# A change to a kernel

A Trainium2 kernel in raw Bass. Each change is traced through the code before it is run; then its result is given, and at the end why.

## The inputs

From the reference program:

~~~python
kernel_name = 'mk_gps_d1_gnn_r8_82fce6'
~~~

The reference program's inputs, by name, type and shape:

~~~text
x: float32 [6250, 256]
src: int32 [106250]
dst: int32 [106250]
edge_attr_16: float32 [106250, 16]
L0_gnn_W1: float32 [256, 256]
L0_gnn_att_src1: float32 [8, 32]
L0_gnn_att_dst1: float32 [8, 32]
L0_gnn_W_e1: float32 [16, 256]
L0_gnn_att_e1: float32 [8, 32]
L0_gnn_b1: float32 [256]
L0_gnn_W2: float32 [256, 256]
L0_gnn_att_src2: float32 [8, 32]
L0_gnn_att_dst2: float32 [8, 32]
L0_gnn_W_e2: float32 [16, 256]
L0_gnn_att_e2: float32 [8, 32]
L0_gnn_b2: float32 [256]
L0_mix_W_qkv: float32 [256, 768]
L0_mix_b_qkv: float32 [768]
L0_mix_W_out: float32 [256, 256]
L0_mix_b_out: float32 [256]
L0_ffn_router_w1: float32 [256, 128]
L0_ffn_router_b1: float32 [128]
L0_ffn_router_w2: float32 [128, 6]
L0_ffn_router_b2: float32 [6]
L0_ffn_expert_w1: float32 [6, 256, 256]
L0_ffn_expert_b1: float32 [6, 256]
L0_ffn_expert_w2: float32 [6, 256, 256]
L0_ffn_expert_b2: float32 [6, 256]
L0_ffn_expert_w3: float32 [6, 256, 256]
L0_ffn_expert_b3: float32 [6, 256]
~~~

## The kernel

This version passes the check below. Parts that the changes do not touch are left out, as marked.

~~~python
from contextlib import ExitStack
import numpy as np
import concourse.bass as bass
from concourse import mybir
F32 = mybir.dt.float32
BF16 = mybir.dt.bfloat16
I32 = mybir.dt.int32
U32 = mybir.dt.uint32
ALU = mybir.AluOpType
ACT = mybir.ActivationFunctionType
AX = mybir.AxisListType
P = 128
N = 6250
E = 106250
F = 256
H = 8
C = F // H
D_EDGE = 16
NEXP = 6
NB = 50
NP = NB * P
GT = P // H
NG = -(-E // (P * GT))
T = NG * GT
EP = T * P
ROW = F + 2 * H
NPC = 3 * H
TW = F + H + NPC // 2
L = 2 * T
NFIX = -(-T // P)
WIN = P + 1
# ... lines 32 to 49 left out
def build(nc, x, src_t, dst_t, dst_g, first_row, last_row, fix_t, fix_next, edge_b, W1, W2, att, we, cols, Wqkv, bqkv, Wout, rw1, rb1, rw2, rb2, ew1, eb1, ew2, eb2, ew3, eb3, out):
    with ExitStack() as top:
        def sb(name, shape, dt=F32, ctx=top):
            return ctx.enter_context(nc.sbuf_tensor(name, shape, dt))
        def pb(name, shape, ctx):
            return ctx.enter_context(nc.psum_tensor(name, shape, F32))
        def sem(name, ctx):
            return ctx.enter_context(nc.semaphore(name))
        table = [nc.dram_tensor(f"table{l}", (NP + l * NFIX * P, TW), F32).ap() for l in range(2)]
        node = nc.dram_tensor("node", (NP + NFIX * P, MW), F32).ap()
# ... lines 60 to 63 left out
        base = nc.dram_tensor("base", (NP, F), F32).ap()
        ident = sb("ident", [P, P])
        acc = sb("acc", [P, 2, NP])
# ... lines 67 to 70 left out
        parts = sb("parts", [P, T, 2, 2])
        src_sb = sb("src_sb", [P, T + GT], I32)
        rel = sb("rel", [P, T])
        islast = sb("islast", [P, T])
        first_sb = sb("first_sb", [1, T], I32)
        row_iota = sb("row_iota", [P, P])
# ... lines 77 to 95 left out
        colw = sb("colw", [P, NB, 2])
# ... lines 97 to 99 left out
        first(nc, sb, pb, sem, locals())
        for layer in range(2):
            edges(nc, sb, pb, sem, locals())
            if layer == 0:
                join(nc, sb, pb, sem, locals())
# ... lines 105 to 107 left out
        last_join(nc, sb, pb, sem, locals())
# ... lines 109 to 113 left out
        dispatch(nc, sb, pb, sem, locals())
        experts(nc, sb, pb, sem, locals())
def pieces_of(eng, row, high, rest):
    exact, parts = row[..., F + H:ROW], row[..., F + H:TW].bitcast(BF16)
# ... lines 118 to 125 left out
def first(nc, sb, pb, sem, v):
    ident, wext, wedge, gbias, cst = v["ident"], v["wext"], v["wedge"], v["gbias"], v["cst"]
    begins, ends_sep, ends_same = v["begins"], v["ends_sep"], v["ends_same"]
    src_sb, rel, islast = v["src_sb"], v["rel"], v["islast"]
    row_iota, hsel, wkq, bkq, vw, vwi = (v[k] for k in ("row_iota", "hsel", "wkq", "bkq", "vw", "vwi"))
    mvs, rstd, negm, colw, bvwk = v["mvs"], v["rstd"], v["negm"], v["colw"], v["bvwk"]
    x, table, turned_x, marks, rel_rows = v["x"], v["table"][0], v["turned_x"], v["marks"], v["rel_rows"]
    NGQ = NG // 4
    with ExitStack() as ctx:
        def tmp(name, shape, dt=F32):
            return sb("t_" + name, shape, dt, ctx)
# ... lines 137 to 151 left out
        cols = tmp("cols", [P, 8])
# ... lines 153 to 239 left out
        def _(pool):
            nc.gpsimd.iota(pcol[:], pattern=[[0, 1]], base=0, channel_multiplier=1).then_inc(s["iota"], 1)
            nc.gpsimd.iota(irow[:], pattern=[[1, P]], base=0, channel_multiplier=0).then_inc(s["iota"], 1)
            nc.gpsimd.iota(ihead[:].rearrange("p a (h c) -> p a h c", c=C), pattern=[[4, 2], [1, 4], [0, C]],
                           base=0, channel_multiplier=0).then_inc(s["iota"], 1)
            nc.gpsimd.iota(inode[:], pattern=[[P, NB]], base=0, channel_multiplier=1).then_inc(s["iota"], 1)
# ... lines 246 to 248 left out
            nc.gpsimd.memset(ones[:], 1.0).then_inc(s["iota"], 1)
            pool.wait_ge(s["iota"], 5)
# ... lines 251 to 262 left out
        def _(vec):
            def numbers():
                vec.wait_ge(s["iota"], 5)
# ... lines 266 to 290 left out
            def distances():
# ... lines 292 to 306 left out
                nc.vector.tensor_tensor(rel[:], dst_sb[:], first_b[:], ALU.subtract).then_inc(s["rel"], 1)
# ... lines 308 to 412 left out
        def _(act):
            act.dma_start(wext[:, :, 0, 0:F], v["W1"].rearrange("(a p) f -> p a f", p=P)).then_inc(s["w"], 16)
            act.dma_start(att1[:], v["att"][0:2].unsqueeze(0).broadcast_to((P, 2, F))).then_inc(s["w"], 16)
# ... lines 416 to 426 left out
            def rows(n):
# ... lines 428 to 430 left out
                for b in range(2):
                    op = nc.scalar.activation(row[:, n % RR, b, 0:ROW], ps_row[n % 2][b][:, 0:ROW], ACT.Copy)
# ... lines 433 to 446 left out
        def _(pe):
# ... lines 448 to 467 left out
            def distances():
                pe.wait_ge(s["rel"], 1)
                for b in range(NFIX):
                    m = min(P, T - b * P)
                    last = nc.tensor.transpose(late[b // 4][0:m, b % 4 * P:b % 4 * P + P], rel[:, b * P:b * P + m], ident[:])
# ... lines 473 to 481 left out
            def products():
# ... lines 483 to 489 left out
                for a in range(2):
                    for b in range(2):
                        last = nc.tensor.matmul(late[0][:, F + a:F + a + 1], wo[:, b, a * P:a * P + P], cols[:, 6 + b:7 + b],
# ... lines 493 to 505 left out
def edges(nc, sb, pb, sem, v):
    layer = v["layer"]
    ident, acc, ends = v["ident"], v["acc"], v["ends"]
    x, marks, turned_x, squares, base_rows = v["x"], v["marks"], v["turned_x"], v["squares"], v["base"]
    wkq, bkq, vw, vwi, kvw, bvwk = (v[k] for k in ("wkq", "bkq", "vw", "vwi", "kvw", "bvwk"))
    rstd, negm, colw, kx, ksums, qs = (v[k] for k in ("rstd", "negm", "colw", "kx", "ksums", "qs"))
# ... lines 512 to 518 stand in the diff
        idx = tmp("idx", [P, 2, GT], I32)
        rows = [tmp(f"rows{q}", [P, GT, TW]) for q in range(2)]
# ... lines 521 to 527 stand in the diff
        xT = tmp("xT", [P, 2, 2, P])
        xr = tmp("xr", [P, 2, F])
        if layer == 0:
            xc = tmp("xc", [P, F])
            kq = tmp("kq", [P, 2 * F])
            k2 = tmp("k2", [P, F])
            q2 = tmp("q2", [P, 2, F])
            q4 = tmp("q4", [P, F])
            k2r = tmp("k2r", [P, F])
            k4 = tmp("k4", [P, F])
            k2s = tmp("k2s", [P, 1])
            kcols = tmp("kcols", [P, NB, 4])
            inv = tmp("inv", [P, 2])
        else:
            q2 = tmp("q2", [P, 2, F])
# ... lines 543 to 551 left out
        less = tmp("less", [P, P])
        tot = tmp("tot", [P, P])
        prob = tmp("prob", [P, P])
        msg = tmp("msg", [P, RM, F])
        ps_al = pb(f"e{layer}_ps_al", [P, 512], ctx)
        ps_pr = [pb(f"e{layer}_ps_pr{q}", [P, 512], ctx) for q in range(2)]
# ... lines 558 to 564 stand in the diff
                 "mark0", "mark1", "x0", "x1", "xT0", "xT1")
        if layer == 0:
            names += ("kq", "kqc", "xc", "k2", "q2", "inv", "k2r", "kx", "cols", "qo0", "qo1")
        else:
            names += ("q20", "q21", "q2T", "q2c", "mix", "base", "bo0", "bo1", "kxs", "kxT", "kxc", "kv", "kvw")
        s = {n: sem(f"e{layer}_{n}", ctx) for n in names}
        s_on = sem(f"e{layer}_on", ctx)
# ... lines 572 to 574 left out
        def _(sp):
            def fetch(g, q, i):
                sp.wait_ge(s["scores"], g + 1)
                sp.dma_start(relb[:, q], v["rel_rows"][bass.ds(g * GT, GT), :].unsqueeze(0).broadcast_to((P, GT, P))
                             ).then_inc(s[f"rel{q}"], 16)
                sp.dma_start(eattr[:, q], v["edge_b"][:, bass.ds(g * 2, 2), :]).then_inc(s[f"eattr{q}"], 16)
            def fetch_marks(g, q):
                if not isinstance(g, int) or g >= 2:
                    sp.wait_ge(s["prob"], g - 1)
                sp.dma_start(mark[:, q], marks[bass.ds(g, 1)].rearrange("a k h e -> (a k h) e").rearrange("p (m e) -> p m e", m=2)
                             ).then_inc(s[f"mark{q}"], 16)
            def step(g, q, i):
                fetch(g, q, i)
                if not isinstance(g, int) or g >= 1:
                    fetch_marks(g - 1, 1 - q)
            for g in range(4):
                step(g, g % 2, g // 2)
                if g == 0:
                    sp.dma_start(dst_score[:], table[0:NP, F + H:TW].rearrange("(b p) f -> p b f", p=P)).then_inc(s["pieces"], 16)
            for i in range(2, NG // 2):
                for q in range(2):
                    step(2 * i + q, q, i)
            fetch_marks(NG - 1, 1)
        @block.gpsimd
        def _(pool):
            pool.sem_inc(s_on, 1)
            def gather(g, q):
                pool.wait_ge(s["idx"], g + 1)
                for k in range(GT):
                    pool.wait_ge(s["msg"], 16 * g + k + 1)
                    nc.gpsimd.indirect_dma_start(
                        out=rows[q][:, k, :], out_offset=None, in_=table[0:NP],
                        in_offset=bass.IndirectOffsetOnAxis(ap=idx[:, q, k:k + 1], axis=0)).then_inc(s[f"rows{q}"], 16)
            for i in range(0, NG // 2):
                for q in range(2):
# ... lines 610 to 622 stand in the diff
                    if g > 0:
                        vec.wait_ge(s["part"], 3 * g)
                elif r == 1:
                    vec.wait_ge(s["scores"], g + 2)
                else:
                    vec.wait_ge(s["part"], 3 * g + r - 1)
                for far, number in enumerate((v["pcolf"], v["pfar"])):
                    op = nc.vector.tensor_scalar(hotT[:, r % 2, far], relb[:, q, 4 * r:4 * r + 4, :], number[:, 0:1], None,
                                                 ALU.is_equal)
                op.then_inc(s["hotT"], 1)
# ... lines 633 to 641 stand in the diff
                nc.vector.tensor_copy(idx[:, q, :], src_sb[:, bass.ds(g * GT, GT)]).then_inc(s["idx"], 1)
            def leaky(g, q, i, more=True):
                vec.wait_ge(s[f"rows{q}"], 256 * i + 256)
                if more:
                    indices(g + 2, q)
                vec.wait_ge(s["scores"], g + 3)
# ... lines 648 to 659 left out
            def less_highest(g, q):
# ... lines 661 to 663 left out
                nc.vector.tensor_copy(ends[:, bass.ds(g, 1), :, 0:1].rearrange("p a b c -> p (a b c)"), seg[:, 0:P:P - 1])
            def running(g, q):
                vec.wait_ge(s["ex"], g + 2)
                nc.vector.tensor_tensor_scan(run[q], mark[:, q, 1, 0:P], ex[q],
                                             0.0, ALU.mult, ALU.add)
                vec.drain()
            def whole(g, q):
                nc.vector.tensor_tensor_scan(tot[:, ::-1], mark[:, q, 0, 1:P + 1][:, ::-1], run[q][:, ::-1], -BIG, ALU.add, ALU.max)
                vec.drain()
                nc.vector.tensor_copy(ends[:, bass.ds(g, 1), :, 1:2].rearrange("p a b c -> p (a b c)"), tot[:, 0:P:P - 1])
                nc.vector.tensor_single_scalar(run[q], tot[:], 1e-16, ALU.add)
                vec.drain()
            def inverse(q):
                nc.vector.reciprocal(seg[:], run[q])
                vec.drain()
            def probability(g, q):
                if not isinstance(g, int) or g > 0:
                    vec.wait_ge(s["probT"], g)
# ... lines 682 to 687 stand in the diff
                nc.vector.tensor_single_scalar(k2s[:], k2s[:], EPS_DIV, ALU.add)
                vec.drain()
                nc.vector.reciprocal(inv[:, 0:1], k2s[:])
                vec.drain()
                nc.vector.tensor_tensor(inv[:, 1:2], inv[:, 0:1], rstd[:, bass.ds(g, 1)], ALU.mult).then_inc(s["inv"], 1)
            def keys_sums():
                vec.wait_ge(s["cols"], NB + 1)
                nc.vector.tensor_reduce(ksums[:, 0:4], kcols[:].rearrange("p g c -> p c g"), AX.X, ALU.add)
            def mixed(g, q, i):
                vec.wait_ge(s["mix"], g + 1)
                vec.wait_ge(s[f"x{q}"], 16 * i + 16)
                if not isinstance(g, int) or g >= 2:
                    vec.wait_ge(s[f"bo{q}"], 16 * i)
                nc.vector.tensor_tensor(base[:, q], ps_b[:, 0:F], xr[:, q], ALU.add)
                vec.drain()
                nc.vector.scalar_tensor_tensor(base[:, q], ps_b[:, F:2 * F], qs[:, 3, bass.ds(g, 1)], base[:, q],
                                               ALU.mult, ALU.add).then_inc(s["base"], 1)
# ... lines 705 to 721 left out
                                                        ALU.mult, ALU.add)
                op.then_inc(s["kvw"], 1)
            def step(g, q, i, softmax=True, ahead=True):
                n, p = g + 1, 1 - q
# ... lines 726 to 742 stand in the diff
                        highest(n, p, i if p == 1 else i + 1)
                    if softmax and k == 8:
                        less_highest(n, p)
                    if softmax and k == 10:
                        running(n, p)
                    if softmax and k == 11:
                        whole(n, p)
                    if softmax and k == 12:
                        inverse(p)
                        probability(n, p)
            vec.sem_inc(s["msg"], 32)
            vec.wait_ge(s_on, 1)
            for c in range(2):
                nc.vector.tensor_copy(iota[c], row_iota[:])
            vec.drain()
            indices(0, 0)
            indices(1, 1)
            if layer == 0:
# ... lines 761 to 768 stand in the diff
            less_highest(0, 0)
            running(0, 0)
            whole(0, 0)
            inverse(0)
            probability(0, 0)
            for r in range(4):
                turned_hots(1, 1, r, 0)
            if layer == 1:
                key_values()
            for i in range(0, NG // 2 - 1):
                step(2 * i, 0, i)
                step(2 * i + 1, 1, i)
            step(NG - 2, 0, NG // 2 - 1, ahead=False)
            step(NG - 1, 1, NG // 2 - 1, softmax=False, ahead=False)
            if layer == 0:
                keys_sums()
        @block.scalar
        def _(act):
            first = [act.alloc_register(f"e{layer}_act{k}") for k in range(GT)]
# ... lines 788 to 799 stand in the diff
                    if layer == 0:
                        act.wait_ge(s["xc"], g)
                act.dma_start(xT[:, q], turned_x[bass.ds(i, 1), :, :, q * P:q * P + P].rearrange("a p b n -> (a p) b n")
                             ).then_inc(s[f"xT{q}"], 16)
                act.dma_start(xr[:, q], x[bass.ds(g * P, P), :]).then_inc(s[f"x{q}"], 16)
                if layer == 1:
                    act.dma_start(q2[:, q], squares[bass.ds(g * P, P), :]).then_inc(s[f"q2{q}"], 16)
            def store_block(g, q):
                if layer == 0:
                    act.wait_ge(s["q2"], g + 1)
                    act.dma_start(squares[bass.ds(g * P, P), :], q2[:, q]).then_inc(s[f"qo{q}"], 16)
                else:
                    act.wait_ge(s["base"], g + 2)
                    act.dma_start(base_rows[bass.ds(g * P, P), :], base[:, q]).then_inc(s[f"bo{q}"], 16)
            def rows_centred(g, q, i):
                act.wait_ge(s[f"x{q}"], 16 * i + 16)
                act.wait_ge(s["kx"], g + 1)
                nc.scalar.activation(xc[:], xr[:, q], ACT.Identity, bias=negm[:, bass.ds(g, 1)]).then_inc(s["xc"], 1)
            def columns(g):
                act.wait_ge(s["kx"], g + 2)
                nc.scalar.activation(kcols[:, bass.ds(g, 1), :].rearrange("p a b -> p (a b)"), ps_a[:, 0:4], ACT.Copy
                                     ).then_inc(s["cols"], 1)
            def block_squares(g, q, i):
                act.wait_ge(s["kqc"], g + 1)
                nc.scalar.activation(k2[:], kq[:, F:2 * F], ACT.Square, accum_out=k2s[:]).then_inc(s["k2"], 1)
                if not isinstance(g, int) or g >= 2:
                    act.wait_ge(s[f"qo{q}"], 16 * i)
                nc.scalar.activation(q2[:, q], kq[:, 0:F], ACT.Square, accum_out=qs[:, 0, bass.ds(g, 1)]).then_inc(s["q2"], 1)
                act.wait_ge(s["q2"], g + 1)
                nc.scalar.activation(q4[:], q2[:, q], ACT.Square, accum_out=qs[:, 1, bass.ds(g, 1)])
            def keys_scaled(g):
                act.wait_ge(s["inv"], g + 1)
                nc.scalar.activation(k2r[:], k2[:], ACT.Copy, scale=inv[:, 1:2])
                nc.scalar.activation(k4[:], k2[:], ACT.Square, scale=inv[:, 0:1]).then_inc(s["k2r"], 1)
            def squares_turned(g):
                act.wait_ge(s["q2T"], g + 1)
                nc.scalar.activation(q2T[:], ps_a[:, 0:2 * P].rearrange("p (a n) -> p a n", a=2), ACT.Copy).then_inc(s["q2c"], 1)
            def step(g, q, i, softmax=True):
                act.reg_load(first, first_sb[0:1, bass.ds(g * GT, GT)])
# ... lines 839 to 866 stand in the diff
            fetch_block(0, 0, 0)
            if layer == 1:
                act.wait_ge(s["kxT"], 1)
                nc.scalar.activation(kxT[:], ps_a[:].rearrange("p (b c) -> p b c", b=2), ACT.Copy).then_inc(s["kxc"], 1)
            exps(0, 0)
            step(0, 0, 0)
            step(1, 1, 0)
            for i in range(1, NG // 2 - 2):
                step(2 * i, 0, i)
# ... lines 876 to 885 stand in the diff
        def _(pe):
            at_block = [pe.alloc_register(f"e{layer}_pe{k}") for k in range(GT)]
            def scores(g, q, r, i):
                if r == 0:
                    if not isinstance(g, int) or g > 0:
                        pe.wait_ge(s["less"], g)
                    pe.wait_ge(s["pieces"], 16)
                    pe.wait_ge(s[f"eattr{q}"], 16 * i + 16)
                    for a in range(2):
                        nc.tensor.matmul(parts_al[:, H * a:H * a + H, 0:H], eattr[:, q, a, :],
                                         wedge[:, layer], start=(a == 0), stop=False,
                                         skip_group_check=True)
                    pe.reg_load(at_block, v["block_sb"][0:1, bass.ds(g * GT, GT)])
                pe.wait_ge(s["hotT"], 4 * g + r + 1)
                for k in range(4):
                    m = 4 * r + k
                    b = pe.snap(at_block[m], min_val=0, max_val=N // P)
                    for far in range(2):
                        op = nc.tensor.matmul(parts_al[:, m, :], hotT[:, r % 2, far, k, :],
                                              pieces[:, bass.ds(b + far, 1), :].rearrange("p a c -> p (a c)"), start=False,
                                              stop=(r == 3 and k == 3 and far == 1), skip_group_check=True)
                op.then_inc(s["scores" if r == 3 else "part"], 1)
            def turn_alpha(g):
                pe.wait_ge(s["leaky"], g + 1)
                nc.tensor.transpose(turned_al, lr[:], ident[:]).then_inc(s["turned"], 1)
# ... lines 911 to 932 stand in the diff
                    nc.tensor.matmul(ps_a[:, a:a + 1], k2r[:, a * P:a * P + P], colw[:, bass.ds(g, 1), 0:1].rearrange("p a b -> p (a b)"),
                                     start=(a == 0), stop=True, skip_group_check=True)
                    op = nc.tensor.matmul(ps_a[:, 2 + a:3 + a], k4[:, a * P:a * P + P],
                                          colw[:, bass.ds(g, 1), 1:2].rearrange("p a b -> p (a b)"),
                                          start=False, stop=True, skip_group_check=True)
                op.then_inc(s["kx"], 1)
            def turn_squares(g, q, i):
                pe.wait_ge(s[f"q2{q}"], 16 * i + 16)
                pe.wait_ge(s["q2c"], g + 1)
                for a in range(2):
                    op = nc.tensor.transpose(ps_a[:, a * P:a * P + P], q2[:, q, a * P:a * P + P], ident[:])
                op.then_inc(s["q2T"], 1)
            def mix(g, q, i):
# ... lines 946 to 948 left out
                for a in range(2):
                    nc.tensor.matmul(ps_b[:, 0:F], xT[:, q, a, :], vwi[:, a, :], start=(a == 0), stop=(a == 1),
                                     skip_group_check=True)
                for a in range(2):
                    op = nc.tensor.matmul(ps_b[:, F:2 * F], q2T[:, a, :], kvw[:, a, :], start=(a == 0), stop=(a == 1),
                                          skip_group_check=True)
                op.then_inc(s["mix"], 1)
            def step(g, q, i, softmax=True, ahead=True):
# ... lines 957 to 982 stand in the diff
                pe.wait_ge(s["xc"], 1)
                for a in range(2):
                    op = nc.tensor.matmul(ps_b[:, a * F:a * F + F], ident[:], xc[:], start=(a == 0), stop=False, skip_group_check=True)
                op.then_inc(s["kx"], 1)
            else:
                pe.sem_inc(s["q2c"], 1)
                pe.sem_inc(s["base"], 1)
                pe.wait_ge(s["kxs"], 1)
                for b in range(2):
                    for a in range(2):
                        op = nc.tensor.transpose(ps_a[:, b * F + a * P:b * F + a * P + P], kxs[:, a, b * P:b * P + P], ident[:])
# ... lines 994 to 996 left out
            if layer == 1:
# ... lines 998 to 1005 left out
            if layer == 1:
                pe.wait_ge(s["kvw"], 1)
            step(0, 0, 0)
            step(1, 1, 0)
            for i in range(1, NG // 2 - 1):
                step(2 * i, 0, i)
                step(2 * i + 1, 1, i)
            step(NG - 2, 0, NG // 2 - 1, ahead=False)
            step(NG - 1, 1, NG // 2 - 1, softmax=False, ahead=False)
def join(nc, sb, pb, sem, v):
    acc, ends, parts = v["acc"], v["ends"], v["parts"]
# ... lines 1017 to 1020 left out
    with ExitStack() as ctx:
        def tmp(name, shape, dt=F32):
            return sb(f"j_{name}", shape, dt, ctx)
# ... lines 1024 to 1027 left out
        ex, weight = fwd, mx
# ... lines 1029 to 1031 left out
        total = tmp("total", [P, 2, T])
# ... lines 1033 to 1040 left out
        ps = [pb(f"j_{q}", [P, 512], ctx) for q in range(4)]
        ps_row = [[pb(f"j_row{q}{k}", [P, 512], ctx) for k in range(2)] for q in range(2)]
        names = ("pick", "picked", "less", "ex", "weight", "inv", "spread", "taken", "total", "hT", "row", "rowc",
# ... lines 1044 to 1049 left out
        def _(sp):
            def store(n, q):
                sp.wait_ge(s["split"], n + 1)
                sp.dma_start(result[bass.ds(n * CH, CH), 0:TW].rearrange("(b p) f -> p b f", p=P), row[:, q]
# ... lines 1054 to 1059 left out
        def _(pool):
# ... lines 1061 to 1069 left out
            nc.gpsimd.tensor_tensor(ksums[:, 4:6], ksums[:, 2:4], cst[:, 1:2].broadcast_to((P, 2)), ALU.pow)
# ... lines 1071 to 1081 left out
        def _(pe):
# ... lines 1083 to 1102 left out
            pe.sem_inc(s["row"], 2)
# ... lines 1104 to 1110 left out
            def spreads(half):
                for f in range(4):
                    pe.wait_ge(s["taken" if half else "picked"], f + 1 if half else f + 5)
# ... lines 1114 to 1121 left out
            for half in range(2):
                for f in range(2):
                    pe.wait_ge(s["taken"], 4 + 2 * half + f + 1)
# ... lines 1125 to 1127 left out
            for f in range(NFIX):
# ... lines 1129 to 1131 left out
                slot, k = divmod(f % 4, 2)
# ... lines 1133 to 1140 left out
        def _(act):
# ... lines 1142 to 1166 left out
            act.sem_inc(s["on"], 1)
            act.sem_inc(s["rowc"], 2)
# ... lines 1169 to 1174 left out
            nc.scalar.activation(ex[:], top[:], ACT.Exp).then_inc(s["ex"], 1)
# ... lines 1176 to 1178 left out
            for h in range(2):
                act.wait_ge(s["total"], h + 1)
                op = nc.scalar.activation(fixT[:, h, :], total[:, h, :], ACT.Relu, bias=gbias[:, 0, h:h + 1])
            op.then_inc(s["fixT"], 1)
            for f in range(NFIX):
                n = min(P, T - f * P)
                slot, k = divmod(f % 4, 2)
                act.wait_ge(s["fix"], f + 1)
                nc.scalar.activation(fix[0:n, f, 0:ROW], ps_row[slot][k][0:n, 0:ROW], ACT.Copy).then_inc(s["fixc"], 1)
        @block.vector
        def _(vec):
# ... lines 1190 to 1196 left out
            vec.wait_ge(s["ex"], 1)
# ... lines 1198 to 1206 left out
            for half in range(2):
                for f in range(4):
                    vec.wait_ge(s["spread"], 4 * half + f + 1)
                    nc.vector.tensor_tensor(
                        a[:, f * Q:f * Q + Q].rearrange("p (t e) -> p t e", e=2),
                        ps[f][:, 0:Q].rearrange("p (t e) -> p t e", e=2),
                        parts[:, f * Q // 2:f * Q // 2 + Q // 2, half, :], ALU.mult).then_inc(s["taken"], 1)
# ... lines 1214 to 1216 left out
            for half in range(2):
# ... lines 1218 to 1221 left out
                op.then_inc(s["total"], 1)
# ... lines 1223 to 1227 left out
def last_join(nc, sb, pb, sem, v):
    acc, ends, parts, fix, node, base = v["acc"], v["ends"], v["parts"], v["fix"], v["node"], v["base"]
    ident, hsel, gbias, row_iota, cst, logits = v["ident"], v["hsel"], v["gbias"], v["row_iota"], v["cst"], v["logits"]
# ... lines 1231 to 1240 left out
    with ExitStack() as ctx:
        def tmp(name, shape, dt=F32):
            return sb(f"l_{name}", shape, dt, ctx)
# ... lines 1244 to 1247 left out
        ex, weight, inv = fwd, mx, sm[:, 0:T]
        a = tmp("a", [P, L])
        b = tmp("b", [P, 2, L])
        total = a[:].rearrange("p (h t) -> p h t", h=2)
# ... lines 1252 to 1260 left out
        at = tmp("at", [P, 3, NFIX])
# ... lines 1262 to 1270 left out
        ps = [pb(f"l_{q}", [P, 512], ctx) for q in range(4)]
# ... lines 1272 to 1313 left out
        def _(pool):
# ... lines 1315 to 1328 left out
            for m in range(NS):
# ... lines 1330 to 1336 left out
                nc.gpsimd.tensor_tensor(rows[:, :, 0:F], rows[:, :, 0:F], rows[:, :, F:2 * F], ALU.add).then_inc(s["sum"], 1)
# ... lines 1338 to 1341 left out
        def _(pe):
# ... lines 1343 to 1351 left out
            def spread(j):
                if j < 4:
                    pe.wait_ge(s["picked"], 8)
                else:
                    pe.wait_ge(s["taken"], j - 3)
# ... lines 1357 to 1401 left out
            def logit(m):
# ... lines 1403 to 1405 left out
                if kind == "fix":
                    pe.wait_ge(s["total"], 1)
                for k in range(blocks):
                    at = (2 * c + k) * NEXP
                    op = nc.tensor.matmul((ps_l if kind == "row" else ps[1])[0:n, at:at + NEXP], rhT[:, m % 2, k * P:k * P + n], rw2[:], start=True, stop=True,
                                          skip_group_check=True)
                op.then_inc(s["lg"], 1)
            def replace():
                pe.wait_ge(s["scaled"], 1)
                pe.wait_ge(s["total"], 1)
# ... lines 1416 to 1440 left out
        def _(act):
# ... lines 1442 to 1444 left out
            act.dma_start(rb2[:], v["rb2"].rearrange("(a f) -> a f", a=1).broadcast_to((P, NEXP))).then_inc(s["small"], 16)
# ... lines 1446 to 1460 left out
            def rows(m):
# ... lines 1462 to 1466 left out
                nc.scalar.activation(place(m)[:, :, 0:F], ps_row[0:n, 0:blocks * F].rearrange("p (k f) -> p k f", k=blocks),
                                     ACT.Copy).then_inc(s["rowc"], 1)
# ... lines 1469 to 1487 left out
            for m in range(NS + 4):
# ... lines 1489 to 1492 left out
                if m == 0:
                    act.wait_ge(s["less"], 1)
                    nc.scalar.activation(ex[:], top[:], ACT.Exp).then_inc(s["ex"], 1)
                if m == AT - 2:
                    act.wait_ge(s["total"], 1)
# ... lines 1498 to 1507 left out
        def _(vec):
# ... lines 1509 to 1529 left out
            def weights():
                vec.wait_ge(s["picked"], 8)
                vec.wait_ge(s["ex"], 1)
# ... lines 1533 to 1543 left out
            def products(half):
                for f in range(4):
                    j = 4 * half + f
                    vec.wait_ge(s["spread"], j + 1)
                    nc.vector.tensor_tensor(
                        a[:, f * Q:f * Q + Q].rearrange("p (t e) -> p t e", e=2),
                        ps[j % 4][:, 0:Q].rearrange("p (t e) -> p t e", e=2),
                        parts[:, f * Q // 2:f * Q // 2 + Q // 2, half, :], ALU.mult).then_inc(s["taken"], 1)
# ... lines 1552 to 1555 left out
            def whole():
                for j in range(8, 12):
# ... lines 1558 to 1561 left out
                    op.then_inc(s["taken"], 1)
                vec.wait_ge(s["taken"], 12)
                vec.sem_inc(s["total"], 1)
# ... lines 1565 to 1575 left out
            def moments(m):
                n, blocks = lanes(m)
                vec.wait_ge(s["sum"], m + 1)
# ... lines 1579 to 1630 left out
def dispatch(nc, sb, pb, sem, v):
    row_iota, logits, node, fix, fix_put = v["row_iota"], v["logits"], v["node"], v["fix"], v["fix_put"]
    who, owner = v["who"], v["owner"]
    RING = 3
    NQ = -(-NR // 4)
    with ExitStack() as ctx:
        def tmp(name, shape, dt=F32):
            return sb("d_" + name, shape, dt, ctx)
# ... lines 1639 to 1664 left out
        iota = tmp("iota", [P, P], BF16)
# ... lines 1666 to 1677 left out
        s_iota, s_less, s_ex, s_gap, s_e, s_sel, s_ps, s_hot, s_scaled, s_used, s_who, s_weight, s_stored, s_in, s_put = (
            sem("d_" + n, ctx) for n in ("iota", "less", "ex", "gap", "e", "sel", "ps", "hot", "scaled", "used", "who",
# ... lines 1680 to 1693 left out
        def _(pool):
            nc.gpsimd.iota(pcol[:], pattern=[[0, 1]], base=0, channel_multiplier=1).then_inc(s_iota, 1)
            nc.gpsimd.iota(nodei[:], pattern=[[P, NB]], base=1, channel_multiplier=1).then_inc(s_iota, 1)
            nc.gpsimd.iota(it[:], pattern=[[TH, 2], [1, TH]], base=0, channel_multiplier=0).then_inc(s_iota, 1)
# ... lines 1698 to 1743 left out
        def _(vec):
# ... lines 1745 to 1843 left out
            for c in range(NQ):
                n, q, at = of_chunk(c), c % RING, 4 * c
# ... lines 1846 to 1851 left out
                nc.vector.tensor_tensor(
                    lane[:, q, 0:2 * n, :], iota[:].unsqueeze(1).broadcast_to((P, 2 * n, P)),
                    halff[:, 0, at:at + n, :].rearrange("p b j -> p (b j)").unsqueeze(2).broadcast_to((P, 2 * n, P)),
                    ALU.is_equal).then_inc(s_hot, 1)
# ... lines 1856 to 1874 left out
def experts(nc, sb, pb, sem, v):
# ... lines 1876 to 1880 left out
    with ExitStack() as ctx:
        def tmp(name, shape, dt=F32):
            return sb("x_" + name, shape, dt, ctx)
# ... lines 1884 to 1946 left out
        def _(act):
            regs = [act.alloc_register(f"x_act{k}") for k in range(RY)]
            act.sem_inc(s["ytc"], 2)
            act.sem_inc(s["h1c"], 2)
# ... lines 1951 to 1969 left out
        def _(vec):
            regs = [vec.alloc_register(f"x_vec{k}") for k in range(RY + 3)]
            def weights(k, e):
                nc.vector.tensor_copy(w[:, k % 2].rearrange("p m a f -> p m (a f)"),
                                      ew[:, 0:2, bass.ds(e, 1)].rearrange("p m e a f -> p m (e a f)")).then_inc(s["w"], 1)
# ... lines 1975 to 2007 left out
            vec.sem_inc(s["h2c"], 2)
            vec.sem_inc(s["oc"], 2)
# ... lines 2010 to 2016 left out
        def _(pe):
# ... lines 2018 to 2063 left out
            pe.sem_inc(s["h1"], 2)
            pe.sem_inc(s["h2"], 2)
            pe.sem_inc(s["o"], 1)
# ... lines 2067 to 2108 left out
~~~

## The check

Each version is built for the chip and then run in the instruction-level simulator with its race detector on. The run must end, and the outputs must be finite and agree with the reference within bounds. A version can fail by a data race, a semaphore race, a deadlock, NaN or inf, wrong values, a read of memory that it has not written, or a refusal by the build. The simulator fills memory that was never written with NaN and refuses most reads of bytes that still belong to an earlier tile.

## Change 1, to the kernel above

~~~diff
--- before.py
+++ after.py
@@ -512,7 +512,8 @@
     parts, src_sb, rel, islast = v["parts"], v["src_sb"], v["rel"], v["islast"]
     first_sb, row_iota, wedge = v["first_sb"], v["row_iota"], v["wedge"]
     table = v["table"][layer]
-    RM = 8
+    RM = 14
+    RH = 5
     with ExitStack() as ctx:
         def tmp(name, shape, dt=F32):
             return sb(f"e{layer}_{name}", shape, dt, ctx)
@@ -521,7 +522,7 @@
         dst_score = tmp("dst_score", [P, NB, NPC // 2])
         pieces = dst_score[:].bitcast(BF16)
         eattr = tmp("eattr", [P, 2, 2, P])
-        hot = tmp("hot", [P, 2, GT, WIN])
+        hot = tmp("hot", [P, RH, 4, P])
         hotT = tmp("hotT", [P, 2, 2, 4, P], BF16)
         relb = tmp("relb", [P, 2, GT, P], BF16)
         mark = tmp("mark", [P, 2, 2, WIN], BF16)
@@ -558,7 +559,7 @@
         parts_al = ps_al[:, 0:NPC * GT].rearrange("p (k x) -> p k x", k=GT)
         turned_al = ps_al[:, NPC * GT:NPC * GT + P]
         run, ex, iota = ([ps[:, P * c:P * c + P] for ps in ps_pr] for c in (0, 1, 3))
-        ps_sum = [pb(f"e{layer}_ps_sum{q}", [P, 2, F], ctx) for q in range(3)]
+        ps_sum = [pb(f"e{layer}_ps_sum{q}", [P, 2, 2, P], ctx) for q in range(3)]
         ps_a, ps_b = (pb(f"e{layer}_ps_{n}", [P, 512], ctx) for n in "ab")
         names = ("idx", "rows0", "rows1", "pieces", "eattr0", "eattr1", "rel0", "rel1", "hotT", "part",
                  "scores", "leaky", "turned", "less", "ex", "prob", "probT", "msg", "sum", "window", "taken",
@@ -610,13 +611,13 @@
                     gather(2 * i + q, q)
         @block.vector
         def _(vec):
-            def one_hots(g, q, r, c):
-                if g > 1:
-                    vec.wait_ge(s["sum"], 16 * g + 4 * r - 12)
-                if r == 3:
-                    nc.vector.tensor_copy(hot[:, q, :, P:P + 1], islast[:, bass.ds(g * GT, GT)].unsqueeze(2))
-                nc.vector.tensor_tensor(hot[:, q, 4 * r:4 * r + 4, 0:P], iota[c].unsqueeze(1).broadcast_to((P, 4, P)),
-                                        rel[:, bass.ds(g * GT + 4 * r, 4)].unsqueeze(2).broadcast_to((P, 4, P)), ALU.is_equal)
+            def one_hots(g, r, c):
+                slot = (4 * g + r) % RH
+                if 4 * g + r >= RH:
+                    vec.wait_ge(s["sum"], 8 * g + 2 * r)
+                nc.vector.tensor_copy(hot[:, slot, :, P - 1:P], islast[:, bass.ds(g * GT + 4 * r, 4)].unsqueeze(2))
+                nc.vector.tensor_tensor(hot[:, slot, :, 0:P - 1], iota[c][:, 0:P - 1].unsqueeze(1).broadcast_to((P, 4, P - 1)),
+                                        rel[:, bass.ds(g * GT + 4 * r, 4)].unsqueeze(2).broadcast_to((P, 4, P - 1)), ALU.is_equal)
             def turned_hots(g, q, r, i):
                 if r == 0:
                     vec.wait_ge(s[f"rel{q}"], 16 * i + 16)
@@ -633,9 +634,10 @@
             def message(g, q, k):
                 if k == 0:
                     vec.wait_ge(s["probT"], g + 1)
-                vec.wait_ge(s["sum"], 16 * g + 16 + k - RM + 1)
+                if k % 2 == 0:
+                    vec.wait_ge(s["sum"], 8 * g + k // 2 + 9 - RM // 2)
                 nc.vector.tensor_tensor(
-                    msg[:, k % RM, :].rearrange("p (h c) -> p h c", c=C),
+                    msg[:, (16 * g + k) % RM, :].rearrange("p (h c) -> p h c", c=C),
                     rows[q][:, k, 0:F].rearrange("p (h c) -> p h c", c=C),
                     ps_pr[q][:, H * k:H * k + H].unsqueeze(2).broadcast_to((P, H, C)), ALU.mult).then_inc(s["msg"], 1)
             def indices(g, q):
@@ -682,6 +684,8 @@
                 nc.vector.tensor_tensor(prob[:], ex[q], seg[:], ALU.mult).then_inc(s["prob"], 1)
             def keys_centred(g):
                 vec.wait_ge(s["kq"], g + 1)
+                if g > 0:
+                    vec.wait_ge(s["q2"], g)
                 nc.vector.tensor_tensor(kq[:], ps_a[:], bkq[:], ALU.add).then_inc(s["kqc"], 1)
             def keys_scales(g):
                 vec.wait_ge(s["k2"], g + 1)
@@ -726,17 +730,19 @@
                 block_too = not isinstance(g, int) or g < NB
                 for k in range(GT):
                     message(g, q, k)
-                    if block_too and layer == 0:
-                        if k == 10:
-                            keys_centred(g)
-                        if k == 15:
-                            keys_scales(g)
-                    if block_too and layer == 1 and k == 15:
-                        mixed(g, q, i)
-                    if softmax and k in (1, 5, 9, 14):
-                        one_hots(n, p, {1: 0, 5: 1, 9: 2, 14: 3}[k], q)
-                    if ahead and k in (3, 6, 13, 15):
-                        turned_hots(g + 2, q, {3: 0, 6: 1, 13: 2, 15: 3}[k], i + 1)
+                    if layer == 0 and 0 < g <= NB:
+                        if k == 5:
+                            keys_centred(g - 1)
+                        if k == 13:
+                            keys_scales(g - 1)
+                    if layer == 1 and k == 2 and 0 < g <= NB:
+                        mixed(g - 1, p, (g - 1) // 2)
+                    if k in (1, 5, 9):
+                        one_hots(g, {1: 1, 5: 2, 9: 3}[k], q)
+                    if softmax and k == 13:
+                        one_hots(n, 0, q)
+                    if ahead and k in (3, 6, 14, 15):
+                        turned_hots(g + 2, q, {3: 0, 6: 1, 14: 2, 15: 3}[k], i + 1)
                     if softmax and k == 4:
                         leaky(n, p, i if p == 1 else i + 1, more=ahead)
                     if softmax and k == 7:
@@ -761,8 +767,8 @@
                 nc.vector.memset(xc[:], 0.0).then_inc(s["xc"], 1)
             else:
                 scales()
+            one_hots(0, 0, 1)
             for r in range(4):
-                one_hots(0, 0, r, 1)
                 turned_hots(0, 0, r, 0)
             leaky(0, 0, 0)
             highest(0, 0, 0)
@@ -788,12 +794,15 @@
             def exps(g, q):
                 act.wait_ge(s["less"], g + 1)
                 nc.scalar.activation(ex[q], less[:], ACT.Exp).then_inc(s["ex"], 1)
-            def window(g, q, k, at):
-                act.wait_ge(s["window"], 16 * g + k + 1)
-                act.wait_ge(s["sum"], 16 * g + 16 + k + 1)
-                nc.scalar.activation(acc[:, :, bass.ds(at[k], P)], ps_sum[(k + q) % 3][:, :, 0:P], ACT.Copy).then_inc(s["window"], 1)
-                nc.scalar.activation(parts[:, bass.ds(g * GT + k, 1)].rearrange("p t a b -> p (t a) b"),
-                                     ps_sum[(k + q) % 3][:, :, 0:P + 1:P], ACT.Copy).then_inc(s["taken"], 1)
+            def windows(g, k, at):
+                pair = 8 * g + k // 2
+                act.wait_ge(s["sum"], pair + 9)
+                for e in range(2):
+                    act.wait_ge(s["window"], 16 * g + k + e + 1)
+                    nc.scalar.activation(acc[:, :, bass.ds(at[k + e], P)], ps_sum[pair % 3][:, e], ACT.Copy).then_inc(s["window"], 1)
+                nc.scalar.activation(parts[:, bass.ds(g * GT + k, 2)].rearrange("p t a b -> p (t a) b"),
+                                     ps_sum[pair % 3][:].rearrange("p t a n -> p (t a) n")[:, :, 0:P:P - 1], ACT.Copy
+                                     ).then_inc(s["taken"], 1)
             def fetch_block(g, q, i):
                 if not isinstance(g, int) or g >= 2:
                     act.wait_ge(s["kq" if layer == 0 else "base"], g - 1 if layer == 0 else g)
@@ -839,28 +848,28 @@
                 at = [act.snap(first[k], min_val=0, max_val=N) for k in range(GT)]
                 block_too = not isinstance(g, int) or g < NB
                 for k in range(GT):
-                    window(g, q, k, at)
-                    if layer == 0 and (not isinstance(g, int) or 0 < g <= NB):
-                        if k == 1:
+                    if k % 2 == 0:
+                        windows(g, k, at)
+                    if layer == 0:
+                        if k == 5 and 0 < g <= NB:
+                            block_squares(g - 1, 1 - q, (g - 1) // 2)
+                        if k == 7 and 0 < g <= NB:
+                            store_block(g - 1, 1 - q)
+                        if k == 9 and 1 < g <= NB + 1:
+                            columns(g - 2)
+                        if k == 11 and 0 < g <= NB:
+                            rows_centred(g - 1, 1 - q, (g - 1) // 2)
+                        if k == 15 and 0 < g <= NB:
                             keys_scaled(g - 1)
-                        if k == 5:
-                            columns(g - 1)
-                    if block_too and layer == 0:
-                        if k == 8:
-                            rows_centred(g, q, i)
-                        if k == 11:
-                            block_squares(g, q, i)
-                    if block_too and layer == 1 and k == 4:
-                        squares_turned(g)
-                    if block_too and k == 6:
-                        if not isinstance(g, int) or g + 1 < NB:
-                            fetch_block(g + 1, 1 - q, i + q)
-                    if layer == 0 and k == 3 and (not isinstance(g, int) or 0 < g <= NB):
-                        store_block(g - 1, 1 - q)
-                    if softmax and k == 5:
+                    else:
+                        if k == 4 and block_too:
+                            squares_turned(g)
+                        if k == 5 and 0 < g <= NB:
+                            store_block(g - 1, 1 - q)
+                    if k == 12 and g + 1 < NB:
+                        fetch_block(g + 1, 1 - q, i + q)
+                    if softmax and k == 3:
                         exps(g + 1, 1 - q)
-                    if k == 3 and layer == 1 and (not isinstance(g, int) or 0 < g <= NB):
-                        store_block(g - 1, 1 - q)
             act.sem_inc(s["window"], 1)
             act.sem_inc(s["taken"], 3)
             act.sem_inc(s["ex"], 1)
@@ -876,10 +885,10 @@
                 step(2 * i + 1, 1, i)
             for g in range(NG - 4, NG - 1):
                 step(g, g % 2, g // 2)
+            step(NG - 1, 1, NG // 2 - 1, softmax=False)
             if layer == 0:
                 act.wait_ge(s["kx"], NB + 1)
                 nc.scalar.activation(kx[:], ps_b[:].rearrange("p (a f) -> p a f", a=2), ACT.Copy)
-            step(NG - 1, 1, NG // 2 - 1, softmax=False)
             for q in range(2):
                 act.wait_ge(s[("qo" if layer == 0 else "bo") + str(q)], 16 * NB // 2)
         @block.tensor
@@ -911,22 +920,28 @@
             def turn_prob(g, q):
                 pe.wait_ge(s["prob"], g + 1)
                 nc.tensor.transpose(ps_pr[q][:, 0:P], prob[:], ident[:]).then_inc(s["probT"], 1)
-            def total(g, q, k):
-                pe.wait_ge(s["msg"], 16 * g + 32 + k + 1)
-                pe.wait_ge(s["taken"], 16 * g + k + (2 if q == 0 and k < 2 else 1))
-                for a in range(2):
-                    op = nc.tensor.matmul(ps_sum[(k + q) % 3][:, a, 0:WIN], msg[:, k % RM, a * P:a * P + P], hot[:, q, k, :],
-                                          start=(a == 0), stop=True, skip_group_check=True)
+            def totals(g, k):
+                pair = 8 * g + k // 2
+                pe.wait_ge(s["msg"], 16 * g + 32 + k + 2)
+                pe.wait_ge(s["taken"], pair + 1)
+                for e in range(2):
+                    for a in range(2):
+                        op = nc.tensor.matmul(ps_sum[pair % 3][:, e, a], msg[:, (16 * g + k + e) % RM, a * P:a * P + P],
+                                              hot[:, (4 * g + k // 4) % RH, (k + e) % 4], start=(e == 0 and a == 0), stop=True,
+                                              skip_group_check=True)
                 op.then_inc(s["sum"], 1)
             def keys(g, q, i):
                 pe.wait_ge(s[f"xT{q}"], 16 * i + 16)
-                pe.wait_ge(s["cols"], g + 1)
+                if g > 0:
+                    pe.wait_ge(s["kqc"], g)
+                    pe.wait_ge(s["cols"], g)
                 for a in range(2):
                     op = nc.tensor.matmul(ps_a[:], xT[:, q, a, :], wkq[:, a, :], start=(a == 0), stop=(a == 1))
                 op.then_inc(s["kq"], 1)
             def key_sums(g):
                 pe.wait_ge(s["xc"], g + 2)
                 pe.wait_ge(s["k2r"], g + 1)
+                pe.wait_ge(s["kqc"], min(g + 2, NB))
                 for a in range(2):
                     nc.tensor.matmul(ps_b[:, a * F:a * F + F], k2r[:, a * P:a * P + P], xc[:], start=False, stop=False,
                                      skip_group_check=True)
@@ -957,26 +972,28 @@
                 n, p, m, j = g + 1, 1 - q, g + 2, i + 1
                 block_too = not isinstance(g, int) or g < NB
                 for k in range(GT):
-                    total(g, q, k)
-                    if layer == 0 and k == 4 and (not isinstance(g, int) or 0 < g <= NB):
-                        key_sums(g - 1)
-                    if block_too and layer == 0 and k == 8:
-                        keys(g, q, i)
-                    if block_too and layer == 1:
+                    if k % 2 == 1:
+                        totals(g, k - 1)
+                    if layer == 0:
+                        if k == 5 and 1 < g <= NB + 1:
+                            key_sums(g - 2)
+                        if k == 15 and block_too:
+                            keys(g, q, i)
+                    elif block_too:
                         if k == 0:
                             turn_squares(g, q, i)
-                        if k == 8:
+                        if k == 11:
                             mix(g, q, i)
                     if softmax and k == 4:
                         turn_alpha(n)
                     if softmax and k == 12:
                         turn_prob(n, p)
-                    if ahead and k in (9, 10, 13, 15):
-                        scores(m, q, {9: 0, 10: 1, 13: 2, 15: 3}[k], j)
+                    if ahead and k in (9, 10, 14, 15):
+                        scores(m, q, {9: 0, 10: 1, 14: 2, 15: 3}[k], j)
             def ahead_of_all(g, rounds):
                 for r in range(rounds):
                     scores(g, g, r, 0)
-            pe.sem_inc(s["sum"], 16)
+            pe.sem_inc(s["sum"], 8)
             pe.sem_inc(s["scores"], 2)
             if layer == 0:
                 pe.sem_inc(s["cols"], 1)
~~~

### Trace

1. The hunks in order.
 - RM goes from 8 to 14, and RH = 5 is new.
 - `hot` becomes [P,5,4,P].
 - `ps_sum` becomes three tiles of [P,2,2,P].
 - `one_hots` works per quarter, with `islast` in column P-1.
 - `message` waits on `sum` per pair and rotates over 14 slots.
 - `keys_centred` gains a `q2` wait.
 - The DVE step moves the block work to g-1 and `one_hots` to k 1, 5, 9, 13.
 - The prologue makes quarter 0 only.
 - `windows` evacuates a pair.
 - The ACT step is rescheduled, and the `kx` copy moves to the end.
 - `totals`, `keys` and `key_sums` change their waits, and the PE step is rescheduled.
 - `sum` is seeded with 8 instead of 16.

2. Shapes and space.
 - NG = ceil(106250/2048) = 52, so steps are g = 0..51, all Python ints, and T = 832.
 - `hot` goes from 16512 to 10240 bytes and `msg` from 8192 to 14336, a net shrink of 128 bytes.
 - A `ps_sum` tile is 2·2·128·4 = 2048 bytes, one bank.
 - The parts copy reads [P,4,128] at `0:P:P-1`, which gives columns 0 and 127, and writes [P,4,2]. The shapes match.
 - `one_hots` reads one PSUM input (`iota[c]`) and one SBUF input, which DVE allows.

3. Do the `sum` counts hold? After pair p, sum = 8+p+1 = p+9.
 - Hot quarter Q = 4g+r reuses the slot of Q-5, whose last pair is 2Q-9. That needs sum 2Q = 8g+2r, the value written. At Q = 5 it is 10, so pairs 0 and 1 are done.
 - Messages 2p and 2p+1 reuse the slots of pair p-7, which needs p+2. The code has `8 * g + k // 2 + 9 - RM // 2`, which is p+2. For message 14 it is 9, so pair 0 is done. Odd k is covered by the same pair.

4. Does `taken` protect the three banks? The seed is 3, and after pair j the count is j+4. Pair p needs p-3 evacuated, so p+1, as `pe.wait_ge(s["taken"], pair + 1)` says. The increment sits on the last of three ACT reads, and the Trainium skill gives ACT a strict FIFO queue. `window` starts at 1, and the wait 16g+k+e+1 demands every earlier acc write, so overlapping windows keep their order.

5. Is `hot` filled before PE reads it? Quarter 1 is built after message 1, and `totals(g,4)` waits for message 5. Quarter 2 is built after 5 and needed with 9. Quarter 3 is built after 9 and needed with 13. Quarter 0 of g+1 is built at k=13. Each has a later msg increment on the same in-order DVE queue. Quarter 0 of g=0 is in the prologue.

6. Does folding `islast` into column 127 spoil results?
 - An edge with rel = 127 can occur only when 128 edges have 128 distinct nodes. That node is then the last one, so `islast` gives its sum in the correct column.
 - Otherwise acc[at+127] receives the last node's partial sum. E = 100000+6250 suggests a self edge for every node, so the next start is at most at+127.
 - The next window covers that column with a true sum or zero, or rewrites the stray value when its start is unchanged. The next larger start clears it.
 - The final leftover lies at at+127. The 246 padding edges fill tile 831, so with a start near 6250 this is column 6377, beyond N and inside NP = 6400. It is finite, and a one-hot zero times finite stays zero. Code that masks padded nodes is left out.

7. PE flags. Only e=0, a=0 has start. It clears the bank's bits, and the other three outputs are disjoint columns that overwrite because their bits are clear. None of them accumulates, so no partial sum is lost.

8. Layer 0, `ps_a`.
 - `keys(g-1)` writes it at k=15 of step g-1. `keys_centred(g-1)` reads at k=5 of step g.
 - `key_sums(g-2)` waits kqc ≥ g, then writes columns 0:4. `columns(g-2)` waits kx ≥ g (seed 1 plus g-1).
 - `keys(g)` waits cols ≥ g, which is exactly columns(g-2), and kqc ≥ g.
 - At g = 50 there is no keys(50). Could `key_sums(49)` at step 51 pass columns(48)? It waits k2r ≥ 50, and `keys_scaled(49)` follows columns(48) on ACT.

9. Layer 0 SBUF reuse.
 - `kq`: keys_centred(g-1) waits q2 ≥ g-1, the last reader of g-2.
 - `k2r` and `k4`: keys_scaled(g-1) follows columns(g-2), which saw kx ≥ g.
 - `xc`: rows_centred(g-1) waits kx ≥ g.
 - `xr` and `xT`: fetch_block(g+1) waits kq ≥ g and xc ≥ g+1 = seed + rows_centred(g-1), which was issued at k=11 just before.
 - `q2` slots: `qo` ≥ 16·((g-1)//2) counts all prior stores of that parity.
 - `inv`: the wait k2 ≥ g comes after keys_scaled(g-2) on ACT.

10. Layer 1. mixed(g-1) waits mix ≥ g, x of parity p, and bo. fetch_block(g+1) waits base ≥ g+1 (seed 1 plus g), so `xr` is free. The waits in front of `mix` are left out. Still, totals(g,10) at k=11 needs message 11, issued after mixed(g-1) at k=2, so `ps_b` is free. store_block(g-1) waits base ≥ g+1.

11. Could the new order deadlock? Take a middle step g.
 - ACT blocks at k=3 in `exps(g+1)` until DVE k=8. Up to k=8 DVE needs, among others, sum up to 8g+6, kq ≥ g, and turn_alpha at PE k=4. PE totals at k=1, 3, 5 need taken ≤ 8g+3, met by the previous step. Totals at k=7 and 9 need windows 0 and 2, issued before exps. No cycle.
 - DVE k=10 takes ex from ACT k=3. DVE k=13 needs k2 ≥ g from ACT k=5, which needs kqc from DVE k=5. DVE k=14 needs sum 8g+9, which is pair 8g.
 - turned_hots r=2 needs part from PE k=9, and PE scores r=2 at k=14 needs DVE k=14. r=3 needs PE k=10.
 - PE key_sums at k=5 needs kqc ≥ g from DVE k=5, whose kq came at step g-1.
 - PE keys at k=15 needs cols from ACT k=9, xT from ACT k=12 of step g-1. All go backwards.

12. The ends. keys_centred covers 0..49 (g 1..50), and key_sums and columns cover 0..49 (g 2..51). kx reaches 51 = NB+1 in step 51, and cols reaches 51. The moved copy of `kx` stands after ACT step 51, so columns(49), which PE does not need for ending, comes first. Stores number 25 per parity, matching 16·25. In the first trips keys(0) skips its kqc and cols waits, and keys(1) needs kqc 1 and cols 1 (the seed).

13. PSUM neighbours on `ps_pr`. In step g, one_hots read `iota[q]`, and messages read ps_pr[q]. exps and turn_prob write ps_pr[1-q]. exps waits for less(g+1), after which DVE touches ps_pr[1-q] only once ex arrives. The prologue's iota[1] bank is idle, because exps(0) uses bank 0.

14. No fault is found. The riskiest access is key_sums writing `ps_a` between keys and columns, closed by `pe.wait_ge(s["kqc"], min(g + 2, NB))`. Next is the stray column 127, closed by the following window's overwrite. The remaining doubt lies in the left-out padding and masking code. The forecast is a pass.

Verdict before the run: it passes the check (chance of passing: 84 in 100).

### Result

The version passed the check. It also gave the right result on a Trainium2 chip.

## Why change 1 passed

A near version failed with a data race:

~~~text
PsumBankConflict: PSUM bank conflict (core 0): Activation WRITE(e0_ps_pr1) and the earlier DVE READ(e0_ps_pr1) both use PSUM bank 2, partitions 0-31, and nothing orders them: the earlier instruction is DVE instruction #315 and engine Activation is only synchronized with DVE instructions through #311.
Prior Instruction I-5316 : DVE TensorTensor out=[dt.float32@e0_hot_set+1536:[[2560, 128], [128, 4], [1, 127]]] in=[dt.float32@e0_ps_pr1_set+384:[[512, 128], [0, 4], [1, 127]], dt.float32@rel_set+12:[[832, 128], [1, 4], [0, 127]]] op=AluOpType.is_equal 
[cut]
~~~

From that version to this one (the hunks that bear on the fault; 6 others are left out):

~~~diff
--- before.py
+++ after.py
@@ -559,6 +559,5 @@
         parts_al = ps_al[:, 0:NPC * GT].rearrange("p (k x) -> p k x", k=GT)
         turned_al = ps_al[:, NPC * GT:NPC * GT + P]
-        run, ex = ([ps[:, P * c:P * c + P] for ps in ps_pr] for c in (0, 1))
-        ps_cols, iota = ps_pr[0][:, 3 * P:3 * P + 4], ps_pr[1][:, 3 * P:4 * P]
+        run, ex, iota = ([ps[:, P * c:P * c + P] for ps in ps_pr] for c in (0, 1, 3))
         ps_sum = [pb(f"e{layer}_ps_sum{q}", [P, 2, 2, P], ctx) for q in range(3)]
         ps_a, ps_b = (pb(f"e{layer}_ps_{n}", [P, 512], ctx) for n in "ab")
@@ -613,10 +612,10 @@
         @block.vector
         def _(vec):
-            def one_hots(g, r):
+            def one_hots(g, r, c):
                 slot = (4 * g + r) % RH
                 if 4 * g + r >= RH:
                     vec.wait_ge(s["sum"], 8 * g + 2 * r)
                 nc.vector.tensor_copy(hot[:, slot, :, P - 1:P], islast[:, bass.ds(g * GT + 4 * r, 4)].unsqueeze(2))
-                nc.vector.tensor_tensor(hot[:, slot, :, 0:P - 1], iota[:, 0:P - 1].unsqueeze(1).broadcast_to((P, 4, P - 1)),
+                nc.vector.tensor_tensor(hot[:, slot, :, 0:P - 1], iota[c][:, 0:P - 1].unsqueeze(1).broadcast_to((P, 4, P - 1)),
                                         rel[:, bass.ds(g * GT + 4 * r, 4)].unsqueeze(2).broadcast_to((P, 4, P - 1)), ALU.is_equal)
             def turned_hots(g, q, r, i):
@@ -732,15 +731,15 @@
                 for k in range(GT):
                     message(g, q, k)
-                    if block_too and layer == 0:
+                    if layer == 0 and 0 < g <= NB:
+                        if k == 5:
+                            keys_centred(g - 1)
                         if k == 13:
-                            keys_centred(g)
-                    if layer == 0 and k == 11 and 0 < g <= NB:
-                        keys_scales(g - 1)
+                            keys_scales(g - 1)
                     if layer == 1 and k == 2 and 0 < g <= NB:
                         mixed(g - 1, p, (g - 1) // 2)
                     if k in (1, 5, 9):
-                        one_hots(g, {1: 1, 5: 2, 9: 3}[k])
+                        one_hots(g, {1: 1, 5: 2, 9: 3}[k], q)
                     if softmax and k == 13:
-                        one_hots(n, 0)
+                        one_hots(n, 0, q)
                     if ahead and k in (3, 6, 14, 15):
                         turned_hots(g + 2, q, {3: 0, 6: 1, 14: 2, 15: 3}[k], i + 1)
@@ -760,5 +759,6 @@
             vec.sem_inc(s["msg"], 32)
             vec.wait_ge(s_on, 1)
-            nc.vector.tensor_copy(iota, row_iota[:])
+            for c in range(2):
+                nc.vector.tensor_copy(iota[c], row_iota[:])
             vec.drain()
             indices(0, 0)
@@ -768,5 +768,5 @@
             else:
                 scales()
-            one_hots(0, 0)
+            one_hots(0, 0, 1)
             for r in range(4):
                 turned_hots(0, 0, r, 0)
~~~

The easiest place to break is the number row that `one_hots` reads: it lies in PSUM, in the banks that ScalarE fills with `ex`.

In step g, `exps(g + 1, 1 - q)` writes `ps_pr[1-q]` once `less` has counted step g+1's DVE work at k = 8. The quarter built at k = 9 is issued after that increment. Here it reads `iota[c]` with c = q, the other bank. DVE next touches `ps_pr[1-q]` in `running` at k = 10, behind its wait on `ex`. The prologue reads `iota[1]` before `less_highest(0, 0)`, and `exps(0, 0)` writes only `ps_pr[0]`.

The near version had one row, `ps_pr[1][:, 3*P:4*P]`, for every step. Its message names that read: `e0_hot_set+1536` with 512 elements a slot is slot 3, and `rel_set+12` is quarter 3 of g = 0, so `one_hots(0, 3)` at k = 9. The ScalarE write to `e0_ps_pr1` is likely `exps(1, 1)`, ordered only through DVE #311, before #315. The columns differ (run, ex, iota), but the bank and partitions are the same.

The deciding rule comes from the PSUM page and the message: two engines must be ordered per bank and quadrant, reads included, not per address.

The trace in hindsight. The forecast was right. Step 13 decided it: it pairs `iota[q]` with writes to `ps_pr[1-q]` and notes that DVE returns there "only once ex arrives". Step 14 ranked `key_sums` on `ps_a` as the riskiest access, while the near run broke on the `iota` bank of step 13. Step 6 rested partly on left-out masking of padded nodes, and step 10 on left-out waits before `mix`. The passing result settles both for these inputs: the stray column 127 does no harm and no deadlock arises.

To carry over. When a constant operand is kept in a PSUM bank that another engine also writes, and work is moved across the semaphore increment that releases that writer, check every read of the bank issued after that increment, whatever columns it reads.
